# Splitting the start-up fill of the q/k operand buffers by ring, and loading the first pair's k operand per batch

A Trainium2 kernel in raw Bass, reviewed for correctness before it was run.

## The reference

~~~python
import numpy as np
import jax
import jax.numpy as jnp
def _softmax(x, axis=-1):
    return jax.nn.softmax(x, axis=axis)
def _gelu(x):
    return jax.nn.gelu(x, approximate=True)
def _silu(x):
    return jax.nn.silu(x)
def _sigmoid(x):
    return jax.nn.sigmoid(x)
def _layernorm(x, axis=-1, eps=1e-05):
    m = jnp.mean(x, axis=axis, keepdims=True)
    v = jnp.var(x, axis=axis, keepdims=True)
    return (x - m) / jnp.sqrt(v + eps)
def _scatter_add(tgt, idx, src, axis=0):
    return tgt.at[idx].add(src)
def _segment_sum(src, seg, n):
    return jax.ops.segment_sum(src, seg, n)
kernel_name = 'mk_seq_postln_d1_jaxref_r8_02c4b4'
def setup_inputs(seed: int=0):
    np.random.seed(seed)
    _w = jnp.asarray
    def _L0_attn_setup():
        import jax, jax.numpy as jnp
        import numpy as np
        DIM = 128
        HEADS = 16
        DIM_HEAD = DIM // HEADS
        LATENT = DIM // 4
        SCALE = DIM_HEAD ** (-0.5)
        key = jax.random.key(seed)
        ks = jax.random.split(key, 8)
        B, S = (2, 256)
        init = lambda k, shape, fan_in: jax.random.normal(k, shape, jnp.float32) * fan_in ** (-0.5)
        return {'x': jax.random.normal(ks[0], (B, S, DIM), jnp.float32), 'Wq': init(ks[1], (DIM, DIM), DIM), 'bq': jnp.zeros((DIM,), jnp.float32), 'Wl': init(ks[2], (DIM, LATENT), DIM), 'bl': jnp.zeros((LATENT,), jnp.float32), 'Wk': init(ks[3], (LATENT, DIM), LATENT), 'bk': jnp.zeros((DIM,), jnp.float32), 'Wv': init(ks[4], (LATENT, DIM), LATENT), 'bv': jnp.zeros((DIM,), jnp.float32), 'Wo': init(ks[5], (DIM, DIM), DIM), 'bo': jnp.zeros((DIM,), jnp.float32)}
    _L0_attn_in = _L0_attn_setup()
    def _L0_ffn_setup():
        import jax, jax.numpy as jnp
        import numpy as np
        B, L, H, E, FF, C = (4, 256, 128, 8, 512, 2)
        key = jax.random.key(seed)
        ks = jax.random.split(key, 6)
        s = 0.02
        return {'x': jax.random.normal(ks[0], (B, L, H), dtype=jnp.float32), 'Wg': jax.random.normal(ks[1], (H, E), dtype=jnp.float32) * s, 'W1': jax.random.normal(ks[2], (E, H, FF), dtype=jnp.float32) * s, 'b1': jnp.zeros((E, FF), dtype=jnp.float32), 'W2': jax.random.normal(ks[3], (E, FF, H), dtype=jnp.float32) * s, 'b2': jnp.zeros((E, H), dtype=jnp.float32)}
    _L0_ffn_in = _L0_ffn_setup()
    _d = {'L0_attn_x': _L0_attn_in['x'], 'L0_attn_Wq': _L0_attn_in['Wq'], 'L0_attn_bq': _L0_attn_in['bq'], 'L0_attn_Wl': _L0_attn_in['Wl'], 'L0_attn_bl': _L0_attn_in['bl'], 'L0_attn_Wk': _L0_attn_in['Wk'], 'L0_attn_bk': _L0_attn_in['bk'], 'L0_attn_Wv': _L0_attn_in['Wv'], 'L0_attn_bv': _L0_attn_in['bv'], 'L0_attn_Wo': _L0_attn_in['Wo'], 'L0_attn_bo': _L0_attn_in['bo'], 'L0_ffn_Wg': _L0_ffn_in['Wg'], 'L0_ffn_W1': _L0_ffn_in['W1'], 'L0_ffn_b1': _L0_ffn_in['b1'], 'L0_ffn_W2': _L0_ffn_in['W2'], 'L0_ffn_b2': _L0_ffn_in['b2']}
    _x0 = _d['L0_attn_x']
    _d['L0_attn_x'] = jax.random.normal(jax.random.fold_in(jax.random.key(seed), 1), (16, 256, 128), dtype=_x0.dtype)
    del _x0
    return _d
def reference(L0_attn_x, L0_attn_Wq, L0_attn_bq, L0_attn_Wl, L0_attn_bl, L0_attn_Wk, L0_attn_bk, L0_attn_Wv, L0_attn_bv, L0_attn_Wo, L0_attn_bo, L0_ffn_Wg, L0_ffn_W1, L0_ffn_b1, L0_ffn_W2, L0_ffn_b2):
    def _L0_attn_ref(x, Wq, bq, Wl, bl, Wk, bk, Wv, bv, Wo, bo):
        import jax, jax.numpy as jnp
        import numpy as np
        DIM = 128
        HEADS = 16
        DIM_HEAD = DIM // HEADS
        LATENT = DIM // 4
        SCALE = DIM_HEAD ** (-0.5)
        B, S, D = x.shape
        H, Dh = (HEADS, DIM_HEAD)
        q = (x @ Wq + bq).reshape(B, S, H, Dh)
        latent = x @ Wl + bl
        k = (latent @ Wk + bk).reshape(B, S, H, Dh)
        v = (latent @ Wv + bv).reshape(B, S, H, Dh)
        scores = jnp.einsum('bihd,bjhd->bhij', q, k) * SCALE
        attn = jax.nn.softmax(scores, axis=-1)
        out = jnp.einsum('bhij,bjhd->bihd', attn, v).reshape(B, S, D)
        out = out @ Wo + bo
        return out
    def _L0_ffn_ref(x, Wg, W1, b1, W2, b2):
        import jax, jax.numpy as jnp
        import numpy as np
        B, L, H, E, FF, C = (4, 256, 128, 8, 512, 2)
        b, l, h = x.shape
        e = Wg.shape[1]
        n = b * l
        k = min(max(int(n * C / e), 1), n)
        xt = x.reshape(n, h)
        S = jax.nn.sigmoid(xt @ Wg).T
        G, I = jax.lax.top_k(S, k)
        ex = xt[I]
        hid = jax.nn.gelu(jnp.einsum('ekh,ehf->ekf', ex, W1) + b1[:, None, :], approximate=False)
        out = (jnp.einsum('ekf,efh->ekh', hid, W2) + b2[:, None, :]) * G[..., None]
        new_x = jnp.zeros_like(xt).at[I.reshape(-1)].add(out.reshape(-1, h))
        return new_x.reshape(b, l, h)
    x = L0_attn_x
    x = _layernorm(x + _L0_attn_ref(x, L0_attn_Wq, L0_attn_bq, L0_attn_Wl, L0_attn_bl, L0_attn_Wk, L0_attn_bk, L0_attn_Wv, L0_attn_bv, L0_attn_Wo, L0_attn_bo), axis=-1)
    x = _layernorm(x + _L0_ffn_ref(x, L0_ffn_Wg, L0_ffn_W1, L0_ffn_b1, L0_ffn_W2, L0_ffn_b2), axis=-1)
    return x
_drawn_inputs = setup_inputs
def setup_inputs(seed=0):
    import zlib
    import numpy as np
    out = dict(_drawn_inputs(seed))
    spreads = {'L0_attn_bq': (0.0, 0.436),
     'L0_attn_bl': (0.0, 0.1),
     'L0_attn_bk': (0.0, 0.8),
     'L0_attn_bv': (0.0, 0.1),
     'L0_attn_bo': (0.0, 0.1),
     'L0_ffn_b1': (0.0, 0.427),
     'L0_ffn_b2': (0.0, 0.1)}
    factors = {}
    for name, (base, spread) in spreads.items():
        noise = np.random.default_rng([zlib.crc32(name.encode()), seed]).standard_normal(out[name].shape)
        drawn = base * np.exp(spread * noise) if base else spread * noise
        out[name] = jnp.asarray(drawn.astype(out[name].dtype))
    for name, factor in factors.items():
        out[name] = (out[name] * factor).astype(out[name].dtype)
    return out
~~~

## The kernel before

This version passed the check below.

Parts that the change does not touch are left out, as marked.

~~~python
from contextlib import ExitStack
import concourse.bass as bass
from concourse import mybir
P = 128
ALU = mybir.AluOpType
ACT = mybir.ActivationFunctionType
AX = mybir.AxisListType.X
F32 = mybir.dt.float32
F32R = mybir.dt.float32r
BF16 = mybir.dt.bfloat16
F16 = mybir.dt.float16
I32 = mybir.dt.int32
U32 = mybir.dt.uint32
BATCHES, SEQ, D = 16, 256, 128
HEADS, DH, LATENT = 16, 8, 32
EXPERTS, FF = 8, 512
TOKENS = BATCHES * SEQ
CAPACITY = TOKENS * 2 // EXPERTS
TILES = TOKENS // P
PAIRS = BATCHES // 2
NPART = TILES * EXPERTS
SCALE = DH ** -0.5
EPS = 1e-5
NR = NG = 4
TERMS = 3
GATED = D + EXPERTS
CHUNKS = CAPACITY // P
SEARCH_STEPS = 12
FBLK = FF // P
GROUPS = [(0, 2), (2, 6)]
HOT_TILES = [16, 4]
HOT_PARTS = [TILES // tiles for tiles in HOT_TILES]
EARLY_TURN = (1, 6)
BLOCKS = [[(0, 2)], [(2, 4), (6, 2)]]
TURN_CHUNK = 3
ID_BASE = TOKENS // 2
ALL_HEADS = BATCHES * HEADS
LEAD = 14
AFTER_PV = LEAD + HEADS + 2
PREP_AT = {"xT": -9, "latent": -7, "k": -4, "q": 0, "v": 25}
MAX_AT = 5
TAIL_AT = {"norm": 3, "oT": 6, "y": 10, "xcT": 14, "logits": 18}
STATS_AT, RAW_AT, WG_AT = 12, 2, 10
SLOTS, LOAD_X_AT = 3, 4
N_PERMS = 4 * 2
PREP_STEPS = 2 * HEADS
def schedule():
# ... lines 48 to 51 left out
    for m in range(BATCHES * NG):
        at.setdefault(NR * m + MAX_AT, []).append(("max", m))
    for b in range(BATCHES):
        for job, step in TAIL_AT.items():
            at.setdefault(HEADS * b + AFTER_PV + step, []).append((job, b))
    return at
JOBS_AT = schedule()
PROLOGUE = [(job, 0) for job in PREP_AT]
NUMBER = {job: n for n, job in enumerate(PROLOGUE + [job for step in sorted(JOBS_AT) for job in JOBS_AT[step]])}
STEPS = max(JOBS_AT) + 1
# ... lines 62 to 69 left out
def post_ln_layer(nc, x, Wq, bq, Wl, bl, Wk, bk, Wv, bv, Wo, bo, Wg, W1, b1, W2, b2, out):
    with ExitStack() as ctx:
        def sb(name, shape, dt=F32):
            return ctx.enter_context(nc.sbuf_tensor(name, shape, dt))
        def psum(name, shape):
            return ctx.enter_context(nc.psum_tensor(name, shape, F32))
        def sem(name):
            return ctx.enter_context(nc.semaphore(name))
        q_split = nc.dram_tensor("q_split", [2, NR, 1 + TERMS, DH, NG, 2, SEQ], F32, kind="Internal").ap()
        k_split = nc.dram_tensor("k_split", [2, NR, 1 + TERMS, DH, NG, 2, SEQ], F32, kind="Internal").ap()
        x1_table = nc.dram_tensor("x1_table", [TOKENS, GATED], F32, kind="Internal").ap()
        summed = nc.dram_tensor("summed", [TOKENS, D], F32, kind="Internal").ap()
# ... lines 82 to 108 left out
        q_hi, q_lo = sb("q_hi", [P, 2 * SEQ], F32R), sb("q_lo", [P, 2 * SEQ], F32R)
        v_stage = sb("v_stage", [P, 4, D])
        v_ones = sb("v_ones", [P, 2, 2, HEADS, 32])
        q_stack = sb("q_stack", [P, SLOTS, NR, NG, SEQ], F32R)
        k_stack = sb("k_stack", [P, 2, NG, 2, SEQ], F32R)
        row_max = sb("row_max", [P, NG, 2 * NR])
        shift_t = sb("shift_t", [2 * NR, NG, P], F32R)
        probs = sb("probs", [P, 8, 2 * SEQ])
        oT_raw = sb("oT_raw", [P, 2, SEQ])
        den = sb("den", [P, 2 * HEADS])
        o_nat, oT = sb("o_nat", [P, 2, D]), sb("oT", [P, SEQ])
        stats = sb("stats", [P, TILES, 6])
        mean2, gap, square = sb("mean2", [P, TILES]), sb("gap", [P, TILES]), sb("square", [P, TILES])
        neg_mean = sb("neg_mean", [P, TILES])
        xcT = sb("xcT", [P, SEQ])
        xc_all = sb("xc_all", [P, TILES, D])
        var_all, rstd = sb("var_all", [P, TILES]), sb("rstd", [P, TILES])
        logits = sb("logits", [P, TILES, EXPERTS])
        late_in, experts_in = sem("late_in"), sem("experts_in")
        weights_in, consts_set, perm_done = sem("weights_in"), sem("consts_set"), sem("perm_done")
        bias_made, bias_out, warmed = sem("bias_made"), sem("bias_out"), sem("warmed")
        zeros_set, blocks_out, padding_set = sem("zeros_set"), sem("blocks_out"), sem("padding_set")
        x_in = [sem(f"x_in{p}") for p in range(PAIRS)]
        job_full, job_free = [sem(f"job_full{i}") for i in range(2)], [sem(f"job_free{i}") for i in range(2)]
        b1_out = sem("b1_out")
        rows_biased, latent_one = sem("rows_biased"), sem("latent_one")
        hi_done, k_hi_done, q_hi_done = sem("hi_done"), sem("k_hi_done"), sem("q_hi_done")
        k_cut, q_cut = sem("k_cut"), sem("q_cut")
        k_stored, q_stored = sem("k_stored"), sem("q_stored")
        q_in, k_in = [sem(f"q_in{i}") for i in range(SLOTS)], [sem(f"k_in{i}") for i in range(2)]
        shift_in = [sem(f"shift_in{i}") for i in range(NG)]
        first_full, first_free = sem("first_full"), sem("first_free")
        second_full, exp_done = sem("second_full"), sem("exp_done")
        v_ready, pv_done, o_copied = sem("v_ready"), sem("pv_done"), sem("o_copied")
        den_done, stats_done = sem("den_done"), sem("stats_done")
        indices_set, linked_step = sem("indices_set"), sem("linked_step")
        wg_summed, wg_centred = sem("wg_summed"), sem("wg_centred")
        var_made, means_made = sem("var_made"), sem("means_made")
        lg = sb("lg", [P, TILES, EXPERTS])
        lgT = sb("lgT", [P, 2 * P])
        abs_col, abs_row, bound = sb("abs_col", [P, 1]), sb("abs_row", [1, 1]), sb("bound", [1, 1])
        bound_col = sb("bound_col", [P, 1])
        quarters, widths = sb("quarters", [P, SEARCH_STEPS + 1, 4]), sb("widths", [P, SEARCH_STEPS + 1, 4])
# ... lines 152 to 171 left out
        def by_group(flat):
            return [flat[:, TILES * 32 * first:TILES * 32 * (first + n)].rearrange("p (t e s) -> p t e s", t=TILES, e=n)
                    for first, n in GROUPS]
        hot_a = by_group(probs[:].bitcast(F16).rearrange("p a b -> p (a b)"))
        hT = sb("hT", [P, 2, FBLK, 512])
        hot_b = by_group(hT[:].bitcast(F16).rearrange("p a b c -> p (a b c)"))
# ... lines 178 to 205 left out
        SCATTERED = 16 * CHUNKS
        block = ctx.enter_context(nc.Block())
        def product_of(first, n):
            at = {0: ps_second[:, 0, 0:64], 2: ps_second[:, 1, 0:128], 6: ps_second[:, 0, 64:128]}[first]
            return at[0:32 * n]
        def bank_of(job):
            return ps_job[:, NUMBER[job] % 2]
        def last_free(engine, job):
            if NUMBER[job] >= 2:
                engine.wait_ge(job_free[NUMBER[job] % 2], NUMBER[job] // 2)
        def made(engine, job):
            engine.wait_ge(job_full[NUMBER[job] % 2], NUMBER[job] // 2 + 1)
        def copied_out(engine, job):
            engine.wait_ge(job_free[NUMBER[job] % 2], NUMBER[job] // 2 + 1)
        x_tiled = x.rearrange("b (s p) d -> p (b s) d", p=P)
        summed_rows = summed.rearrange("(p t) d -> p t d", p=P)
        out_rows = out.rearrange("b s d -> (b s) d").rearrange("(p t) d -> p t d", p=P)
        N_WEIGHTS, N_LATE, N_EXPERTS, N_BLOCKS = 8, 3, 2, 3
        BY_DVE = 2
        QT = TILES // 4
        @block.sync
        def _(sp):
            sp.dma_start(rows[:, 0:4, 0:D], x_tiled[:, 0:4]).then_inc(x_in[0], 16)
            for dst, src in ((wl[:], Wl), (bl_col[:], bl.unsqueeze(1)), (wk_nat[:], Wk),
                             (wv[LATENT:LATENT + 1], bv.unsqueeze(0))):
                sp.dma_start(dst, src).then_inc(weights_in, 16)
            block_of = lambda split, first, last: split[:, :, 0, first:last].rearrange("t r d g s i -> (t r) (d g s i)")
            sp.wait_ge(zeros_set, 2)
            sp.dma_start(block_of(q_split, 0, DH), probs[:, 0:2]).then_inc(blocks_out, 16)
            sp.dma_start(block_of(k_split, 1, DH), probs[0:2 * NR * 2 * (DH - 1), 0:2]).then_inc(blocks_out, 16)
            sp.dma_start(block_of(k_split, 0, 1), probs[0:2 * NR * 2, 2:4]).then_inc(blocks_out, 16)
            sp.dma_start(rows[:, 4:8, 0:D], x_tiled[:, 4:8]).then_inc(x_in[1], 16)
            late_loads = [(bo_all[:], bo.unsqueeze(0).to_broadcast([P, D])), (wo[:], Wo), (wg[:], Wg)]
            assert len(late_loads) == N_LATE
            for dst, src in late_loads:
                sp.dma_start(dst, src).then_inc(late_in, 16)
            def load_shift(m):
                b, r = divmod(m, NR)
                copied_out(sp, ("max", m))
                sp.dma_start(q_stack[32 * r:32 * r + 1, b % SLOTS, r].rearrange("p g i -> p (g i)").bitcast(F32),
                             shift_t[:, r].bitcast(F32)).then_inc(shift_in[r], 16)
            def load_w1(e, side):
                sp.dma_start(w1_buf[:, side], W1[e]).then_inc(w1_in[side], 16)
            def load_w2(e, side):
                sp.dma_start(w2_buf[:, side], W2[e].rearrange("(c f) h -> f c h", f=P)).then_inc(w2_in[side], 16)
            expert_loads = [(b2_all[:], b2.rearrange("e h -> (e h)").unsqueeze(0).to_broadcast([P, EXPERTS * D])),
                            (b1_rows[:], b1.rearrange("e (c f) -> (e c) f", f=P))]
            for m in range(BATCHES * NG):
                load_shift(m)
            for dst, src in expert_loads:
                sp.dma_start(dst, src).then_inc(experts_in, 16)
            for side in range(2):
                load_w1(side, side)
                load_w2(side, side)
            sp.wait_ge(rows_scaled, TILES)
            sp.dma_start(summed.rearrange("(t p) d -> p t d", p=P), rows[:, :, 0:D]).then_inc(sum_out, 16)
            sp.wait_ge(gates_made, 1)
            sp.dma_start(x1_table.rearrange("(t p) d -> p t d", p=P), rows[:]).then_inc(table_out, 16)
            for e in range(2, EXPERTS):
                sp.wait_ge(up_full, 8 * (e - 1))
                load_w1(e, e % 2)
                sp.wait_ge(down_full, 2 * (e - 1))
                load_w2(e, e % 2)
            for e in range(EXPERTS):
                sp.wait_ge(scattered[e], SCATTERED)
            for q in range(4):
                sp.dma_start(xc_all[:, q * QT:(q + 1) * QT], summed_rows[:, q * QT:(q + 1) * QT]).then_inc(f_in[q], 16)
            for q in range(4):
                sp.wait_ge(f_done, (QT - BY_DVE) * (q + 1))
                sp.wait_ge(f_done_too, BY_DVE * (q + 1))
                sp.dma_start(out_rows[:, q * QT:(q + 1) * QT], xc_all[:, q * QT:(q + 1) * QT]).then_inc(f_out, 16)
            sp.wait_ge(f_out, 64)
        @block.gpsimd
        def _(pool):
# ... lines 280 to 283 left out
                            pattern=[[-1, P]], channel_multiplier=1).then_inc(consts_set, 1)
            g.memset(ones[:], 1.0).then_inc(consts_set, 1)
            g.memset(eps_col[:], EPS).then_inc(consts_set, 1)
            g.memset(probs[:, 0:2], 0.0).then_inc(zeros_set, 1)
            g.memset(probs[0:4 * NR, 2:4], 1.0).then_inc(zeros_set, 1)
            g.memset(v_ones[:], 0.0).then_inc(hi_done, 1)
            pool.wait_ge(hi_done, 2)
            for i in range(2):
                at = i * (DH + 1) + DH
                ins = g.memset(v_ones[:, :, :, i::2, at:at + 1], 1.0)
            ins.then_inc(consts_set, 1)
            def split(p):
                for job, full, hi, lo_, hi_sem, cut_sem, stored, dram, hi_terms in (
                        ("k", k_full, k_hi, k_lo, k_hi_done, k_cut, k_stored, k_split, (1, 3)),
                        ("q", q_full, q_hi, q_lo, q_hi_done, q_cut, q_stored, q_split, (1, 2))):
                    copied_out(pool, (job, p))
                    if p:
                        pool.wait_ge(stored, 16 * TERMS * p)
                    g.tensor_copy(hi[:], full).then_inc(hi_sem, 1)
                    pool.wait_ge(hi_sem, p + 1)
                    g.tensor_tensor(lo_[:], full, hi[:].bitcast(F32), ALU.subtract).then_inc(cut_sem, 1)
                    if p >= 2 and job == "k":
                        pool.wait_ge(k_in[p % 2], 16 * (p // 2))
                    if p >= 2 and job == "q":
                        for b in (2 * p - 4, 2 * p - 3):
                            pool.wait_ge(q_in[b % SLOTS], 16 * NR * (b // SLOTS + 1))
                    for t in hi_terms:
                        g.dma_start(dram[p % 2, :, t].rearrange("r d g s i -> r (d g s i)"),
                                    hi[:].bitcast(F32)).then_inc(stored, 16)
                    pool.wait_ge(cut_sem, p + 1)
                    g.dma_start(dram[p % 2, :, 6 - sum(hi_terms)].rearrange("r d g s i -> r (d g s i)"),
                                lo_[:].bitcast(F32)).then_inc(stored, 16)
            def load_k(p):
                if p >= 2:
                    pool.wait_ge(second_full, 2 * HEADS * (p - 1))
                pool.wait_ge(k_stored, 16 * TERMS * (p + 1))
                g.dma_start(k_stack[:, p % 2].rearrange("p g s i -> p (g s i)").bitcast(F32),
                            k_split[p % 2].rearrange("r t d g s i -> (r t d) (g s i)")).then_inc(k_in[p % 2], 16)
            def load_q(b):
                if b == 2:
                    pool.wait_ge(padding_set, SLOTS)
                if b >= SLOTS:
                    pool.wait_ge(second_full, HEADS * (b - SLOTS + 1))
                pool.wait_ge(q_stored, 16 * TERMS * (b // 2 + 1))
                for r in range(NR):
                    g.dma_start(q_stack[32 * r:32 * r + 32, b % SLOTS, r].bitcast(F32),
                                q_split[b // 2 % 2, r, :, :, :, b % 2].rearrange("t d g i -> (t d) g i")
                                ).then_inc(q_in[b % SLOTS], 16)
            def copy_v(b):
                side = b % 2
                if b >= 2:
                    pool.wait_ge(pv_done, NG * (b - 1))
                src = v_stage[:, 2 * side:2 * side + 2].rearrange("p j (h d) -> p j h d", h=HEADS)
                for i in range(2):
                    at = i * (DH + 1)
                    g.tensor_copy(v_ones[:, side, :, i::2, at:at + DH], src[:, :, i::2]).then_inc(v_ready, 1)
            def add_bias(p):
                these = rows[:, 4 * p:4 * p + 4, 0:D]
                g.tensor_tensor(these, these, bo_all[:].unsqueeze(1).to_broadcast([P, 4, D]),
                                ALU.add).then_inc(rows_biased, 1)
            g.iota(part_i[:], pattern=[[0, 2]], base=0, channel_multiplier=1).then_inc(indices_set, 1)
            g.iota(col_i[:, 0], pattern=[[0, 16], [1, EXPERTS]], base=0, channel_multiplier=0).then_inc(indices_set, 1)
            g.iota(col_i[:, 1], pattern=[[1, 16], [0, EXPERTS]], base=0, channel_multiplier=0).then_inc(indices_set, 1)
            g.iota(iota32_i[:], pattern=[[1, 32]], base=0, channel_multiplier=0).then_inc(indices_set, 1)
            g.iota(token_i[:], pattern=[[P, TILES]], base=-ID_BASE, channel_multiplier=1).then_inc(indices_set, 1)
            g.memset(ones_b[:], 1.0).then_inc(indices_set, 1)
            pool.wait_ge(indices_set, 6)
            g.affine_select(out=upper_b[:], in_=ones_b[:], compare_op=ALU.is_gt, fill=0.0, base=0,
                            pattern=[[1, P]], channel_multiplier=-1).then_inc(indices_set, 1)
            pool.wait_ge(blocks_out, 16 * N_BLOCKS)
            split(0)
            load_k(0)
            for b in range(2):
                pool.wait_ge(padding_set, b + 1)
                load_q(b)
            copied_out(pool, ("v", 0))
            copy_v(0)
            pool.wait_ge(late_in, 16 * N_LATE)
            made(pool, ("xT", 0))
            add_bias(0)
            for p in range(1, PAIRS):
                made(pool, ("xT", p))
                add_bias(p)
                split(p)
                if p > 1:
                    copied_out(pool, ("v", p - 1))
                    copy_v(2 * p - 2)
                load_k(p)
                load_q(2 * p)
                copy_v(2 * p - 1)
                load_q(2 * p + 1)
            copied_out(pool, ("v", PAIRS - 1))
            for b in range(BATCHES - 2, BATCHES):
                copy_v(b)
            for part in range(HOT_PARTS[0]):
# ... lines 379 to 383 left out
            def gather(e, chunks=every):
                side = e % 2
                if e >= 2:
                    pool.wait_ge(turned, 2 * (e - 1))
                    pool.wait_ge(gates_kept, e - 1)
                for c in chunks:
                    g.indirect_dma_start(taken[:, side, c], None, x1_table,
                                         bass.IndirectOffsetOnAxis(ap=index[:, e, c:c + 1], axis=0)
                                         ).then_inc(taken_in[2 * side + c // 4], 16)
            def scatter(e, chunks=every):
                if e:
# ... lines 395 to 416 left out
        def _(act):
# ... lines 418 to 421 left out
            def evacuate(job, n):
# ... lines 423 to 426 left out
                if job == "xT":
                    ins = s.copy(xT[:], bank)
                elif job == "latent":
                    ins = s.activation(latT[0:LATENT], bank[0:LATENT], ACT.Identity, bias=bl_col[:, 0:1])
                elif job in ("k", "q"):
                    full, col, cut_sem = (k_full, bk_col, k_cut) if job == "k" else (q_full, bq_col, q_cut)
                    if n:
                        act.wait_ge(cut_sem, n)
                    ins = s.activation(full, bank, ACT.Identity, bias=col[:, 0:1])
                elif job == "v":
                    if n:
                        act.wait_ge(v_ready, 4 * n)
                    ins = s.copy(v_stage[:].rearrange("p a b -> p (a b)"), bank)
                elif job == "oT":
                    ins = s.copy(oT[:], bank[:, 0:SEQ])
                else:
# ... lines 443 to 451 left out
            for step in range(STEPS):
                p, k = divmod(step - LOAD_X_AT, PREP_STEPS)
                if k == 0 and 2 <= p + 2 < PAIRS:
                    act.dma_start(rows[:, 4 * p + 8:4 * p + 12, 0:D], x_tiled[:, 4 * p + 8:4 * p + 12]).then_inc(x_in[p + 2], 16)
                for job, n in JOBS_AT.get(step, []):
                    evacuate(job, n)
                head = step - LEAD
                b, k = divmod(head - RAW_AT - 2, HEADS)
                if k == 0 and 1 <= b <= BATCHES:
                    act.wait_ge(pv_done, NG * b)
                    if b >= 2:
# ... lines 463 to 465 left out
                if not 0 <= head < ALL_HEADS:
                    continue
                m, r = divmod(head, NR)
                act.wait_ge(second_full, head + 1)
                if r == 0 and m >= 2:
                    act.wait_ge(pv_done, m - 1)
                s.activation(probs[:, NR * (m % 2) + r], ps_second[:, head % 2], ACT.Exp, scale=SCALE).then_inc(exp_done, 1)
            act.wait_ge(var_made, 1)
            s.activation(rstd[:], var_all[:], ACT.Sqrt, bias=eps_col[:, 0:1], scale=1.0 / D).then_inc(var_rooted, 1)
# ... lines 475 to 487 left out
            for blk in range(2 * EXPERTS):
                for f in range(FBLK):
                    act.wait_ge(up_full, FBLK * blk + f + 1)
                    if f == 0 and blk >= 2:
                        act.wait_ge(down_full, blk - 1)
                    col = FBLK * (blk // 2) + f
# ... lines 494 to 507 left out
        def _(pe):
            t_ = nc.tensor
            pe.wait_ge(consts_set, 2)
            def run_job(job, n):
                last_free(pe, (job, n))
                bank = bank_of((job, n))
                if job == "xT":
                    pe.wait_ge(x_in[n], 16)
                    for c in range(4):
                        mm = t_.transpose(bank[:, c * P:(c + 1) * P], rows[:, 4 * n + c, 0:D], ident[:])
                elif job == "latent":
                    copied_out(pe, ("xT", n))
                    mm = t_.matmul(bank[0:LATENT, :], wl[:], xT[:], start=True, stop=True)
                elif job == "k":
                    copied_out(pe, ("latent", n))
                    mm = t_.matmul(bank, wk[:], latT[0:LATENT], start=True, stop=True)
                elif job == "q":
                    mm = t_.matmul(bank, wq[:], xT[:], start=True, stop=True)
                elif job == "v":
                    for c in range(4):
                        o = bank[:, c * D:(c + 1) * D]
                        mm = t_.matmul(o, latT[:, c * P:(c + 1) * P], wv[:], start=True, stop=True)
                elif job == "max":
                    pe.wait_ge(first_free, NR * (n + 1))
                    mm = t_.transpose(bank[0:2 * NR, 0:P], row_max[:, n % NG], ident[:])
                elif job == "norm":
                    pe.wait_ge(o_copied, n + 1)
                    for i in range(2):
                        for slot_ in range(2):
                            mm = t_.transpose(bank[:, (2 * i + slot_) * P:(2 * i + slot_ + 1) * P],
                                              oT_raw[:, slot_, i * P:(i + 1) * P], ident[:])
                elif job == "oT":
                    copied_out(pe, ("norm", n))
                    for i in range(2):
                        mm = t_.transpose(bank[:, i * P:(i + 1) * P], o_nat[:, i], ident[:])
                elif job == "y":
                    copied_out(pe, ("oT", n))
                    for i in range(2):
                        o = bank[:, i * D:(i + 1) * D]
                        mm = t_.matmul(o, oT[:, i * P:(i + 1) * P], wo[:], start=True, stop=True)
                elif job == "xcT":
                    copied_out(pe, ("y", n))
                    for i in range(2):
                        mm = t_.transpose(bank[:, i * P:(i + 1) * P], xc_all[:, 2 * n + i], ident[:])
                else:
                    copied_out(pe, ("xcT", n))
                    for i in range(2):
                        mm = t_.matmul(bank[:, i * EXPERTS:(i + 1) * EXPERTS], xcT[:, i * P:(i + 1) * P], wgc[:],
                                       start=True, stop=True)
                mm.then_inc(job_full[NUMBER[(job, n)] % 2], 1)
            def first_pass(u):
                b, head = divmod(u, HEADS)
                r, gg = divmod(head, NG)
                ring, side = b // 2 % 2, b % 2
                if head == 0:
                    if side == 0:
                        pe.wait_ge(k_in[ring], 16 * (b // 4 + 1))
                    pe.wait_ge(q_in[b % SLOTS], 16 * NR * (b // SLOTS + 1))
                if u >= 3:
                    pe.wait_ge(first_free, u - 2)
                for i in range(2):
                    mm = t_.matmul(ps_first[:, u % 3, i * SEQ:(i + 1) * SEQ], q_stack[:, b % SLOTS, r, gg, i * P:(i + 1) * P],
                                   k_stack[:, ring, gg, side], start=True, stop=True)
                mm.then_inc(first_full, 1)
            def second_pass(u):
                b, head = divmod(u, HEADS)
                r, gg = divmod(head, NG)
                ring, side = b // 2 % 2, b % 2
                if gg == 0:
                    pe.wait_ge(shift_in[r], 16 * (b + 1))
                if u >= 2:
                    pe.wait_ge(exp_done, u - 1)
                for j in range(2):
                    mm = t_.matmul(ps_second[:, u % 2, j * SEQ:(j + 1) * SEQ], k_stack[:, ring, gg, side, j * P:(j + 1) * P],
                                   q_stack[:, b % SLOTS, r, gg], start=True, stop=True)
                mm.then_inc(second_full, 1)
            def pv(m):
                b, r = divmod(m, NR)
                pe.wait_ge(exp_done, NG * (m + 1))
                if r == 0:
# ... lines 588 to 590 left out
                for j in range(2):
                    for gg in range(NG):
                        mm = t_.matmul(ps_pv[32 * gg:32 * gg + 32, r // 2], v_ones[:, b % 2, j, head_of(r, gg)],
                                       probs[:, NG * (m % 2) + gg, j * SEQ:(j + 1) * SEQ],
                                       start=(j == 0 and r % 2 == 0), stop=(j == 1 and r % 2 == 1),
                                       tile_position=(0, 32 * gg), skip_group_check=True)
                mm.then_inc(pv_done, 1)
# ... lines 598 to 607 left out
            for step in range(STEPS):
# ... lines 609 to 616 left out
                if 0 <= head < ALL_HEADS:
                    second_pass(head)
                m, r = divmod(head - 2, NR)
                if r == 0 and 1 <= m <= BATCHES * NG:
                    if m == 1:
                        pe.wait_ge(wg_centred, 1)
# ... lines 623 to 644 left out
            def prefix(mask, which):
# ... lines 646 to 650 left out
                t_.matmul(ps_a[:, 0:NPART], upper_b[:], flat, start=True, stop=False, skip_group_check=True)
                first = tile_sum[:, which, 0:1].to_broadcast([P, P])
                second = tile_sum[:, which, 1:2].to_broadcast([P, P])
                t_.matmul(ps_a[:, 0:P], first, before_b[:], start=False, stop=False, skip_group_check=True)
                t_.matmul(ps_a[:, P:2 * P], first, same_eb[:], start=False, stop=False, skip_group_check=True)
                t_.matmul(ps_a[:, P:2 * P], second, before_b[:], start=False, stop=True,
                          skip_group_check=True).then_inc(tensor_step, 1)
# ... lines 658 to 669 left out
            for group, blocks in enumerate(BLOCKS):
                for t in range(TILES):
                    if t % HOT_TILES[group] == 0:
# ... lines 673 to 676 left out
                        pe.wait_ge(hot_id_made[group], part + 1)
                    for first, n in blocks:
                        es = slice(first - GROUPS[group][0], first - GROUPS[group][0] + n)
                        mm = t_.matmul(product_of(first, n), hot_a[group][:, t, es].rearrange("p e s -> p (e s)"),
                                       hot_b[group][:, t, es].rearrange("p e s -> p (e s)"),
                                       start=(t == 0), stop=(t == TILES - 1), skip_group_check=True)
# ... lines 683 to 685 left out
                pe.wait_ge(vector_step, stepped.next())
                for first, n in blocks:
                    for e in range(n):
                        for k in range(4):
                            mm = t_.matmul(ps_a[32 * k:32 * k + 32, CHUNKS * (first + e):CHUNKS * (first + e + 1)],
                                           ident[0:32 * n, 32 * e:32 * e + 32],
                                           picked[0:32 * n, first // 3, CHUNKS * k:CHUNKS * (k + 1)],
                                           start=True, stop=True, tile_position=(0, 32 * k), skip_group_check=True)
                mm.then_inc(tensor_step, 1)
# ... lines 695 to 705 left out
            def down(blk):
# ... lines 707 to 712 left out
                for c in range(4):
                    if c == TURN_CHUNK and blk + 2 < 2 * EXPERTS:
                        turn(blk + 2)
                    for f in range(FBLK):
# ... lines 717 to 728 left out
        def _(dve):
# ... lines 730 to 733 left out
            for nat, perm in ((wq_nat[:], wq[:]), (wk_nat[:], wk[:]), (bias_rows[:, 0], bias_perm[:, 0]),
                              (bias_rows[:, 1], bias_perm[:, 1])):
                for slot_ in range(2):
                    half = slice(slot_ * D // 2, (slot_ + 1) * D // 2)
                    v.tensor_copy(perm[:, half].rearrange("p (h d g) -> p h d g", h=2, d=DH),
                                  nat[:, half].rearrange("p (g h d) -> p h d g", g=NG, h=2)).then_inc(perm_done, 1)
            dve.wait_ge(bias_made, 1)
            v.tensor_copy(bq_col[:], ps_pv[:, 0, 0:1])
            v.tensor_copy(bk_col[:], ps_pv[:, 0, 1:2]).then_inc(bias_out, 1)
            def take_maxima(u):
                m, r = divmod(u, NR)
                dve.wait_ge(first_full, u + 1)
                if r == 0 and m >= NG:
                    made(dve, ("max", m - NG))
                v.tensor_reduce(row_max[:, m % NG, 2 * r:2 * r + 2], ps_first[:, u % 3].rearrange("p (i j) -> p i j", i=2),
                                AX, ALU.max).then_inc(first_free, 1)
            def evacuate(job, n):
# ... lines 751 to 754 left out
                if job == "max":
                    if n >= NG:
                        dve.wait_ge(shift_in[n % NG], 16 * (n // NG))
                    ins = v.tensor_scalar(shift_t[:, n % NG], bank[0:2 * NR, 0:P], -1.0, None, ALU.mult)
                elif job == "norm":
                    raw = bank.rearrange("p (x c) -> p x c", c=32)[:, :, 0:2 * (DH + 1)].rearrange("p x (h c) -> p x h c", h=2)
                    dens = den[:].rearrange("p (x h) -> p x h", h=2)
                    v.reciprocal(dens.unsqueeze(3), raw[:, :, :, DH:DH + 1]).then_inc(den_done, 1)
                    dve.wait_ge(den_done, n + 1)
                    if n:
                        made(dve, ("oT", n - 1))
                    ins = v.tensor_tensor(o_nat[:].rearrange("p i (y h d) -> p (i y) h d", h=2, d=DH), raw[:, :, :, 0:DH],
                                          dens.unsqueeze(3).to_broadcast([P, 2 * DH, 2, DH]), ALU.mult)
                elif job == "y":
                    dve.wait_ge(rows_biased, n // 2 + 1)
                    ins = v.tensor_tensor(xc_all[:, 2 * n:2 * n + 2], bank[:, 0:2 * D].rearrange("p (i d) -> p i d", i=2),
# ... lines 771 to 800 left out
            for step in range(STEPS):
# ... lines 802 to 809 left out
                b, k = divmod(step - AFTER_PV - STATS_AT, HEADS)
                if k == 0 and 0 <= b < BATCHES:
                    take_stats(b)
            read = Count()
# ... lines 814 to 908 left out
            dve.wait_ge(linked_step, linked.next())
            for group, (first, n) in enumerate(GROUPS):
                these = slot[:].rearrange("p (t e) -> p t e", e=EXPERTS)[:, :, first:first + n]
                v.tensor_scalar(slot_a[group][:], these, 5, None, ALU.arith_shift_right).then_inc(linked_step, 1)
                dve.wait_ge(linked_step, linked.next())
# ... lines 914 to 923 left out
            def pick(group):
                dve.wait_ge(tensor_step, read.next())
                for first, n in BLOCKS[group]:
                    for e in range(n):
                        rows_e = slice(32 * e, 32 * e + 32)
                        ins = v.tensor_copy(picked[rows_e, first // 3], product_of(first, n)[rows_e, rows_e])
                ins.then_inc(vector_step, 1)
                dve.wait_ge(vector_step, sent.next())
            def number(group):
                first, n = GROUPS[group]
                dve.wait_ge(tensor_step, read.next())
                v.tensor_scalar(index[:, first:first + n].rearrange("p e c -> p (e c)"),
                                ps_a[:, CHUNKS * first:CHUNKS * (first + n)], float(ID_BASE), None,
                                ALU.add).then_inc(found, 1)
            def copy_turned(blk):
# ... lines 939 to 941 left out
                if hb:
                    if e >= 2:
                        dve.wait_ge(y_made, CHUNKS * (e - 1))
                    v.tensor_copy(gates[:, e % 2].unsqueeze(2), taken[:, e % 2, :, D + e:D + e + 1]).then_inc(gates_kept, 1)
            dve.wait_ge(k_stored, 16 * TERMS * PAIRS)
            dve.wait_ge(q_stored, 16 * TERMS * PAIRS)
            for part in range(HOT_PARTS[0]):
                one_hot(0, part)
# ... lines 950 to 970 left out
            def add_up(blk):
# ... lines 972 to 976 left out
                dve.wait_ge(gates_kept, e + 1)
                if hb == 0 and e >= 2:
                    dve.wait_ge(scattered[e - 2], SCATTERED)
                for c in range(4):
# ... lines 981 to 997 left out
_INS = ['L0_attn_x', 'L0_attn_Wq', 'L0_attn_bq', 'L0_attn_Wl', 'L0_attn_bl', 'L0_attn_Wk', 'L0_attn_bk',
        'L0_attn_Wv', 'L0_attn_bv', 'L0_attn_Wo', 'L0_attn_bo', 'L0_ffn_Wg', 'L0_ffn_W1', 'L0_ffn_b1',
        'L0_ffn_W2', 'L0_ffn_b2']
def kernel(**inputs):
# ... lines 1002 to 1007 left out
    for name in _INS:
        a = _np.ascontiguousarray(inputs[name])
        arrays[f"in_{name}"] = a
        args.append(nc.dram_tensor(f"in_{name}", a.shape, _mybir.dt.from_np(a.dtype), kind="ExternalInput").ap())
    out = nc.dram_tensor("out", (BATCHES, SEQ, D), F32, kind="ExternalOutput").ap()
# ... lines 1013 to 1015 left out
~~~

## The change

The change shortens the path to the first attention head. The constant zero and one blocks of `q_split` and `k_split` are written per ring, with ring 0 first and ring 1 behind the second x load and the late weights. The pool engine cuts pair 0 before it waits for those blocks. It then loads k for batches 0 and 1 as two half transfers, each with its own semaphore, so that batch 0 can start before batch 1's half has landed.

~~~diff
--- before.py
+++ after.py
@@ -126,8 +126,9 @@
         logits = sb("logits", [P, TILES, EXPERTS])
         late_in, experts_in = sem("late_in"), sem("experts_in")
         weights_in, consts_set, perm_done = sem("weights_in"), sem("consts_set"), sem("perm_done")
         bias_made, bias_out, warmed = sem("bias_made"), sem("bias_out"), sem("warmed")
+        k_half_in = [sem(f"k_half_in{b}") for b in range(2)]
         zeros_set, blocks_out, padding_set = sem("zeros_set"), sem("blocks_out"), sem("padding_set")
         x_in = [sem(f"x_in{p}") for p in range(PAIRS)]
         job_full, job_free = [sem(f"job_full{i}") for i in range(2)], [sem(f"job_free{i}") for i in range(2)]
         b1_out = sem("b1_out")
@@ -228,13 +229,15 @@
             sp.dma_start(rows[:, 0:4, 0:D], x_tiled[:, 0:4]).then_inc(x_in[0], 16)
             for dst, src in ((wl[:], Wl), (bl_col[:], bl.unsqueeze(1)), (wk_nat[:], Wk),
                              (wv[LATENT:LATENT + 1], bv.unsqueeze(0))):
                 sp.dma_start(dst, src).then_inc(weights_in, 16)
-            block_of = lambda split, first, last: split[:, :, 0, first:last].rearrange("t r d g s i -> (t r) (d g s i)")
+            def write_blocks(ring):
+                block_of = lambda split, first, last: split[ring, :, 0, first:last].rearrange("r d g s i -> r (d g s i)")
+                sp.dma_start(block_of(q_split, 0, DH), probs[0:NR * 2 * DH, 0:2]).then_inc(blocks_out, 16)
+                sp.dma_start(block_of(k_split, 1, DH), probs[0:NR * 2 * (DH - 1), 0:2]).then_inc(blocks_out, 16)
+                sp.dma_start(block_of(k_split, 0, 1), probs[0:NR * 2, 2:4]).then_inc(blocks_out, 16)
             sp.wait_ge(zeros_set, 2)
-            sp.dma_start(block_of(q_split, 0, DH), probs[:, 0:2]).then_inc(blocks_out, 16)
-            sp.dma_start(block_of(k_split, 1, DH), probs[0:2 * NR * 2 * (DH - 1), 0:2]).then_inc(blocks_out, 16)
-            sp.dma_start(block_of(k_split, 0, 1), probs[0:2 * NR * 2, 2:4]).then_inc(blocks_out, 16)
+            write_blocks(0)
             sp.dma_start(rows[:, 4:8, 0:D], x_tiled[:, 4:8]).then_inc(x_in[1], 16)
             late_loads = [(bo_all[:], bo.unsqueeze(0).to_broadcast([P, D])), (wo[:], Wo), (wg[:], Wg)]
             assert len(late_loads) == N_LATE
             for dst, src in late_loads:
@@ -247,8 +250,9 @@
             def load_w1(e, side):
                 sp.dma_start(w1_buf[:, side], W1[e]).then_inc(w1_in[side], 16)
             def load_w2(e, side):
                 sp.dma_start(w2_buf[:, side], W2[e].rearrange("(c f) h -> f c h", f=P)).then_inc(w2_in[side], 16)
+            write_blocks(1)
             expert_loads = [(b2_all[:], b2.rearrange("e h -> (e h)").unsqueeze(0).to_broadcast([P, EXPERTS * D])),
                             (b1_rows[:], b1.rearrange("e (c f) -> (e c) f", f=P))]
             for m in range(BATCHES * NG):
                 load_shift(m)
@@ -301,10 +305,13 @@
                         pool.wait_ge(stored, 16 * TERMS * p)
                     g.tensor_copy(hi[:], full).then_inc(hi_sem, 1)
                     pool.wait_ge(hi_sem, p + 1)
                     g.tensor_tensor(lo_[:], full, hi[:].bitcast(F32), ALU.subtract).then_inc(cut_sem, 1)
-                    if p >= 2 and job == "k":
-                        pool.wait_ge(k_in[p % 2], 16 * (p // 2))
+                    if p == 2 and job == "k":
+                        for b in range(2):
+                            pool.wait_ge(k_half_in[b], 16)
+                    elif p > 2 and job == "k":
+                        pool.wait_ge(k_in[p % 2], 16 * ((p - 1) // 2))
                     if p >= 2 and job == "q":
                         for b in (2 * p - 4, 2 * p - 3):
                             pool.wait_ge(q_in[b % SLOTS], 16 * NR * (b // SLOTS + 1))
                     for t in hi_terms:
@@ -315,8 +322,10 @@
                                 lo_[:].bitcast(F32)).then_inc(stored, 16)
             def load_k(p):
                 if p >= 2:
                     pool.wait_ge(second_full, 2 * HEADS * (p - 1))
+                if p == 1:
+                    pool.wait_ge(blocks_out, 2 * 16 * N_BLOCKS)
                 pool.wait_ge(k_stored, 16 * TERMS * (p + 1))
                 g.dma_start(k_stack[:, p % 2].rearrange("p g s i -> p (g s i)").bitcast(F32),
                             k_split[p % 2].rearrange("r t d g s i -> (r t d) (g s i)")).then_inc(k_in[p % 2], 16)
             def load_q(b):
@@ -349,12 +358,14 @@
             g.memset(ones_b[:], 1.0).then_inc(indices_set, 1)
             pool.wait_ge(indices_set, 6)
             g.affine_select(out=upper_b[:], in_=ones_b[:], compare_op=ALU.is_gt, fill=0.0, base=0,
                             pattern=[[1, P]], channel_multiplier=-1).then_inc(indices_set, 1)
+            split(0)
             pool.wait_ge(blocks_out, 16 * N_BLOCKS)
-            split(0)
-            load_k(0)
             for b in range(2):
+                pool.wait_ge(k_stored, 16 * TERMS)
+                g.dma_start(k_stack[:, 0, :, b].bitcast(F32),
+                            k_split[0, :, :, :, :, b].rearrange("r t d g i -> (r t d) g i")).then_inc(k_half_in[b], 16)
                 pool.wait_ge(padding_set, b + 1)
                 load_q(b)
             copied_out(pool, ("v", 0))
             copy_v(0)
@@ -559,10 +570,12 @@
                 b, head = divmod(u, HEADS)
                 r, gg = divmod(head, NG)
                 ring, side = b // 2 % 2, b % 2
                 if head == 0:
-                    if side == 0:
-                        pe.wait_ge(k_in[ring], 16 * (b // 4 + 1))
+                    if b < 2:
+                        pe.wait_ge(k_half_in[b], 16)
+                    elif side == 0:
+                        pe.wait_ge(k_in[ring], 16 * ((b + 2) // 4))
                     pe.wait_ge(q_in[b % SLOTS], 16 * NR * (b // SLOTS + 1))
                 if u >= 3:
                     pe.wait_ge(first_free, u - 2)
                 for i in range(2):
~~~

## The check

The check is the build for the chip, then a run in the instruction-level simulator with its race detector on. The run must end, and the outputs must be finite and agree with the reference within bounds. The ways it can end:

A. it passes
B. a data race: two accesses to the same memory (SBUF, PSUM or DRAM) that nothing orders, a PSUM bank conflict among them
C. a semaphore race: a wait that different increments can meet, or an increment or clear that is not ordered with a wait and can change what the wait sees
D. deadlock or hang: instructions wait on each other for ever, whether the build finds the cycle, the simulator stops, or the run times out
E. NaN or inf turns up in an output or on the way
F. wrong values: finite, but they differ from the reference by more than the check allows
G. a read of memory that was never written or still holds another tile's data, or an access out of bounds
H. the build refuses the kernel: no space, an operand or instruction that the hardware rules do not allow, or a check of the builder such as low-precision accumulation
I. the chip stops the program with an error

## The review, before the run

**Block DMAs and `blocks_out` (least trust).** SP now issues six block DMAs on one semaphore. Three come from `write_blocks(0)` and three from `write_blocks(1)`. Between them stand only the second x load and three late loads, all issued without a wait, so all six can be in flight together and raise `blocks_out` to 96.

Pool still runs `pool.wait_ge(blocks_out, 16 * N_BLOCKS)`, which is 48, and takes that to mean ring 0 is complete. Nothing makes the ring 1 DMAs wait until Pool has passed 48. Ring 0's q block has 65,536 elements, while ring 1's ones block has 8,192. Increments from ring 1 can therefore fill the count while part of ring 0 is outstanding.

The Trainium skill's DMA page says completion is not FIFO per issuing engine. It also says two in-flight DMAs sharing a semaphore can satisfy a wait early. Before the change only three DMAs used this semaphore, and 48 was the full count. The rest of the file keeps separate semaphores for such cases: `x_in[p]`, `f_in[q]`, `taken_in[2 * side + c // 4]` and the new `k_half_in[b]`. The later wait for 96 in `load_k(1)` is sound, because it is the full total.

**Reuse of `probs` (second doubt).** `write_blocks(1)` reads `probs[0:64, 0:2]`, `probs[0:56, 0:2]` and `probs[0:8, 2:4]`. The first four Exp activations write `probs[:, 0..3]`.

ACT waits on `second_full`. PE gets there through `k_half_in`, `q_in` and `shift_in`, and none of these is signalled by ring 1's completion. `load_shift(0)` is merely issued later on the same queue. The 96 wait sits on Pool after `split(1)`, so it does not protect head 0. This is an unordered read and write of SBUF, but it comes later in the run than Pool's wait for 48.

**k_in counts.** `k_in[0]` now starts with `load_k(2)`.
- `split(p)` for p = 3, 4, 5, 6, 7 waits for 16, 16, 32, 32, 48. The loads of that ring before it number 1, 1, 2, 2, 3, so these match.
- PE at b = 2, 4, 6, 8, 10, 12, 14 waits for 16 times 1, 1, 2, 2, 3, 3, 4. These match the loads as well.
- `split(2)` waits for both `k_half_in` semaphores before it rewrites ring 0. This is safe.
- `load_k(2)` waits for `second_full` 32, so both batches of pair 0 have finished with `k_stack[:, 0]`.

**Shapes.**
- Each q block is 4 × 16,384 = 65,536 elements, equal to 64 × 1,024.
- The k zeros are 4 × 14,336 = 57,344, equal to 56 × 1,024.
- The ones are 4 × 2,048 = 8,192, equal to 8 × 1,024, inside the 16 partitions set to one.
- The half k load is [128, 4, 256] on both sides, and the (r t d) strides 65,536, 16,384 and 2,048 merge. No refusal is expected.

**Moved `split(0)`.** It writes terms 1 to 3 of ring 0 and the blocks write term 0, so the DRAM regions are disjoint. It waits on ACT's k and q evacuations, which in the visible code do not depend on the blocks.

**Ring 1 reads.** `load_k(1)` waits for 96 before it reads, and `load_q(2)` follows it in Pool's order. Term 0 of ring 1 is therefore ordered for both.

**Deadlock.** SP reaches `load_shift` without a new wait. Every new wait has a producer issued ahead of it, so no cycle appears.

**Numerics.** The values written and the arithmetic are unchanged.

Chances: A 10%, B 20%, C 62%, D 2%, E 1%, F 1%, G 2%, H 2%, I 0%.

Forecast: C

## The result

The version failed with a semaphore race.

~~~text
SemaphoreRace: Pool (I-295) waits for semaphore $111 blocks_out >= 48, which can be met by SP (I-58) (incremented it to 16), SP (I-59) (incremented it to 32), SP (I-60) (incremented it to 48) and also by SP (I-65) (incremented it to 64), SP (I-66) (incremented it to 80), SP (I-67) (incremented it to 96): on hardware the wait may pass after either.
~~~

## The repair

A later version passed the same check. Against the failing version:

~~~diff
--- before.py
+++ after.py
@@ -122,19 +122,19 @@
         neg_mean = sb("neg_mean", [P, TILES])
         xcT = sb("xcT", [P, SEQ])
         xc_all = sb("xc_all", [P, TILES, D])
         var_all, rstd = sb("var_all", [P, TILES]), sb("rstd", [P, TILES])
         logits = sb("logits", [P, TILES, EXPERTS])
         late_in, experts_in = sem("late_in"), sem("experts_in")
         weights_in, consts_set, perm_done = sem("weights_in"), sem("consts_set"), sem("perm_done")
         bias_made, bias_out, warmed = sem("bias_made"), sem("bias_out"), sem("warmed")
         k_half_in = [sem(f"k_half_in{b}") for b in range(2)]
-        zeros_set, blocks_out, padding_set = sem("zeros_set"), sem("blocks_out"), sem("padding_set")
+        zeros_set, blocks_out, padding_set = sem("zeros_set"), [sem(f"blocks_out{i}") for i in range(2)], sem("padding_set")
         x_in = [sem(f"x_in{p}") for p in range(PAIRS)]
         job_full, job_free = [sem(f"job_full{i}") for i in range(2)], [sem(f"job_free{i}") for i in range(2)]
         b1_out = sem("b1_out")
         rows_biased, latent_one = sem("rows_biased"), sem("latent_one")
         hi_done, k_hi_done, q_hi_done = sem("hi_done"), sem("k_hi_done"), sem("q_hi_done")
         k_cut, q_cut = sem("k_cut"), sem("q_cut")
         k_stored, q_stored = sem("k_stored"), sem("q_stored")
         q_in, k_in = [sem(f"q_in{i}") for i in range(SLOTS)], [sem(f"k_in{i}") for i in range(2)]
         shift_in = [sem(f"shift_in{i}") for i in range(NG)]
@@ -226,21 +226,21 @@
         QT = TILES // 4
         @block.sync
         def _(sp):
             sp.dma_start(rows[:, 0:4, 0:D], x_tiled[:, 0:4]).then_inc(x_in[0], 16)
             for dst, src in ((wl[:], Wl), (bl_col[:], bl.unsqueeze(1)), (wk_nat[:], Wk),
                              (wv[LATENT:LATENT + 1], bv.unsqueeze(0))):
                 sp.dma_start(dst, src).then_inc(weights_in, 16)
             def write_blocks(ring):
                 block_of = lambda split, first, last: split[ring, :, 0, first:last].rearrange("r d g s i -> r (d g s i)")
-                sp.dma_start(block_of(q_split, 0, DH), probs[0:NR * 2 * DH, 0:2]).then_inc(blocks_out, 16)
-                sp.dma_start(block_of(k_split, 1, DH), probs[0:NR * 2 * (DH - 1), 0:2]).then_inc(blocks_out, 16)
-                sp.dma_start(block_of(k_split, 0, 1), probs[0:NR * 2, 2:4]).then_inc(blocks_out, 16)
+                sp.dma_start(block_of(q_split, 0, DH), probs[0:NR * 2 * DH, 0:2]).then_inc(blocks_out[ring], 16)
+                sp.dma_start(block_of(k_split, 1, DH), probs[0:NR * 2 * (DH - 1), 0:2]).then_inc(blocks_out[ring], 16)
+                sp.dma_start(block_of(k_split, 0, 1), probs[0:NR * 2, 2:4]).then_inc(blocks_out[ring], 16)
             sp.wait_ge(zeros_set, 2)
             write_blocks(0)
             sp.dma_start(rows[:, 4:8, 0:D], x_tiled[:, 4:8]).then_inc(x_in[1], 16)
             late_loads = [(bo_all[:], bo.unsqueeze(0).to_broadcast([P, D])), (wo[:], Wo), (wg[:], Wg)]
             assert len(late_loads) == N_LATE
             for dst, src in late_loads:
                 sp.dma_start(dst, src).then_inc(late_in, 16)
             def load_shift(m):
                 b, r = divmod(m, NR)
@@ -318,19 +318,19 @@
                         g.dma_start(dram[p % 2, :, t].rearrange("r d g s i -> r (d g s i)"),
                                     hi[:].bitcast(F32)).then_inc(stored, 16)
                     pool.wait_ge(cut_sem, p + 1)
                     g.dma_start(dram[p % 2, :, 6 - sum(hi_terms)].rearrange("r d g s i -> r (d g s i)"),
                                 lo_[:].bitcast(F32)).then_inc(stored, 16)
             def load_k(p):
                 if p >= 2:
                     pool.wait_ge(second_full, 2 * HEADS * (p - 1))
                 if p == 1:
-                    pool.wait_ge(blocks_out, 2 * 16 * N_BLOCKS)
+                    pool.wait_ge(blocks_out[1], 16 * N_BLOCKS)
                 pool.wait_ge(k_stored, 16 * TERMS * (p + 1))
                 g.dma_start(k_stack[:, p % 2].rearrange("p g s i -> p (g s i)").bitcast(F32),
                             k_split[p % 2].rearrange("r t d g s i -> (r t d) (g s i)")).then_inc(k_in[p % 2], 16)
             def load_q(b):
                 if b == 2:
                     pool.wait_ge(padding_set, SLOTS)
                 if b >= SLOTS:
                     pool.wait_ge(second_full, HEADS * (b - SLOTS + 1))
                 pool.wait_ge(q_stored, 16 * TERMS * (b // 2 + 1))
@@ -354,19 +354,19 @@
             g.iota(col_i[:, 0], pattern=[[0, 16], [1, EXPERTS]], base=0, channel_multiplier=0).then_inc(indices_set, 1)
             g.iota(col_i[:, 1], pattern=[[1, 16], [0, EXPERTS]], base=0, channel_multiplier=0).then_inc(indices_set, 1)
             g.iota(iota32_i[:], pattern=[[1, 32]], base=0, channel_multiplier=0).then_inc(indices_set, 1)
             g.iota(token_i[:], pattern=[[P, TILES]], base=-ID_BASE, channel_multiplier=1).then_inc(indices_set, 1)
             g.memset(ones_b[:], 1.0).then_inc(indices_set, 1)
             pool.wait_ge(indices_set, 6)
             g.affine_select(out=upper_b[:], in_=ones_b[:], compare_op=ALU.is_gt, fill=0.0, base=0,
                             pattern=[[1, P]], channel_multiplier=-1).then_inc(indices_set, 1)
             split(0)
-            pool.wait_ge(blocks_out, 16 * N_BLOCKS)
+            pool.wait_ge(blocks_out[0], 16 * N_BLOCKS)
             for b in range(2):
                 pool.wait_ge(k_stored, 16 * TERMS)
                 g.dma_start(k_stack[:, 0, :, b].bitcast(F32),
                             k_split[0, :, :, :, :, b].rearrange("r t d g i -> (r t d) g i")).then_inc(k_half_in[b], 16)
                 pool.wait_ge(padding_set, b + 1)
                 load_q(b)
             copied_out(pool, ("v", 0))
             copy_v(0)
             pool.wait_ge(late_in, 16 * N_LATE)
~~~

## Why

**The fault.** The failing version puts two groups of DMAs on one semaphore and then waits for a partial count. `write_blocks(0)` and `write_blocks(1)` each issue three DMAs with `.then_inc(blocks_out, 16)`. Pool, after `split(0)`, runs `pool.wait_ge(blocks_out, 16 * N_BLOCKS)`, and `N_BLOCKS` is 3, so the threshold is 48. Pool treats 48 as "ring 0's constant blocks are in DRAM" and then loads `k_split[0, ...]` and ring 0 of `q_split`.

**Order on SP.** After `sp.wait_ge(zeros_set, 2)`, SP issues the three ring 0 block DMAs, one x load, three late loads and the three ring 1 block DMAs. No wait stands between them, and none depends on Pool having passed 48. The message fits this count: I-58 to I-60 bring the semaphore to 16, 32 and 48, I-65 to I-67 bring it to 64, 80 and 96, and the four numbers between match the four loads.

Those totals hold only if completions arrive in issue order. Nothing enforces that, so increments from I-65 to I-67 can make up the 48 while a ring 0 block is outstanding. That is the two-way wait the tool names for Pool I-295.

**Why neighbouring versions pass.** Before the change only three DMAs used `blocks_out`, so 48 was the full total and could be met in one way only. In the failing version the wait in `load_k(1)`, `2 * 16 * N_BLOCKS` = 96, is also a full total and is not named in the message. Only the partial wait is.

**The repair.** `blocks_out` becomes a list of two semaphores. The three `then_inc` calls in `write_blocks` now use `blocks_out[ring]`. The wait after `split(0)` becomes `blocks_out[0]` at 48, and the one in `load_k(1)` becomes `blocks_out[1]` at 48.

Each semaphore now receives exactly three increments of 16, and each wait asks for all of them. Ring 1 can no longer contribute to ring 0's count. This is a cure, because Pool's ring 0 loads now follow completion of every ring 0 block. The change in `load_k` follows from the split and did not mend a wrong wait of its own. No line of the repair is unrelated.

**What is not settled.** Ring 1's DMAs read `probs[0:64, 0:2]` and `probs[0:8, 2:4]`, and the early Exp activations overwrite those slots. Pool's wait on ring 1 comes after `split(1)`, too late to protect head 0 in the code shown. The repair leaves that as it was, and the repaired version passed with the race detector on, so the check did not object.

A visible chain runs through SP's queue: `load_shift(0)` is issued after ring 1's DMAs, PE waits on `shift_in[r]`, and ACT waits on `second_full`. Whether the detector relies on that queue order is not shown. No run shows a wrong output value from the failing version, since the check stopped at the semaphore race.

## On a chip

Harm is possible: the DMA page of the Trainium skill reports that two in-flight DMAs sharing a semaphore can satisfy a wait before the earlier one has landed, with stale data seen on trn2. Here Pool could then load term 0 of ring 0 from `q_split` or `k_split` before its zeros and ones arrive, which could give wrong scores for the first two batches. This rests on that page and the code; no chip run is shown.

## The review in hindsight

The forecast was right. The deciding step was to list all six increments on `blocks_out`, note that SP issues them without a wait, and compare Pool's 48 with the total of 96. The review also correctly cleared the 96 wait in `load_k(1)` as the full total.

One weak step is in the second doubt. The review calls the `probs` reuse "an unordered read and write of SBUF" and passes over the queue with "`load_shift(0)` is merely issued later on the same queue." It gave queue order no weight, even for a read. The DMA page says that within one queue of one engine a later descriptor's completion guarantees that earlier ones have finished reading, though not writing. The hazard here is an earlier read against a later overwrite, so the chain `load_shift(0)`, `shift_in`, `second_full` needed weighing. The repaired version keeps those lines and passes, so the check did not bear the flat statement out. Whether that ordering covers every engine involved on hardware remains unsettled.

## What to carry to other kernels

When a group of DMAs is split into an early part and a late part, recount every wait on their semaphore. A wait for less than the total that is meant to show the early part has landed is sound only if the later increments cannot be in flight while any of the early part is outstanding; otherwise give each part its own semaphore and wait for its full count. Issue order on one queue does not make a partial count mean "the first ones". For a source buffer reused after a DMA, treat finishing to read and finishing to write as separate questions.
